# A change to a kernel

A Trainium2 kernel in raw Bass. Each change is traced through the code before it is run; then its result is given, and at the end why.

## The inputs

From the reference program:

~~~python
kernel_name = 'mk_xattn_ffn_d1_seqx_r8_f20e63'
_drawn_inputs = setup_inputs
def setup_inputs(seed: int=0):
    np.random.seed(seed)
    _w = jnp.asarray
    def _rec_inputs():
        import jax
        import jax.numpy as jnp
        _rk = jax.random.key(seed)
        x = -0.0002928 + 1 * jax.random.normal(jax.random.fold_in(_rk, 1), (16, 128, 256), jnp.float32)
        _lenS = 128 - jax.random.randint(jax.random.fold_in(_rk, 7), (16,), 0, max(1, 128 // 4) + 1, jnp.int32)
        _lenS2 = 128 - jax.random.randint(jax.random.fold_in(_rk, 8), (16,), 0, max(1, 128 // 4) + 1, jnp.int32)
        fside_S2_0 = -0.00337071 + 1.01897 * jax.random.normal(jax.random.fold_in(_rk, 11), (128,), jnp.float32)
        _ctx_2048P = jax.random.normal(jax.random.fold_in(_rk, 12), (16, 16, 256), jnp.float32)
        _ctx_2048c = jax.random.dirichlet(jax.random.fold_in(_rk, 512), 0.3 * jnp.ones((16,), jnp.float32), (16, 128))
        _ctx_2048t = jnp.einsum('bsk,bkd->bsd', _ctx_2048c, _ctx_2048P)
        _ctx_2048t = _ctx_2048t * jax.lax.rsqrt(jnp.mean(jnp.square(_ctx_2048t)) + 1e-12) * 0.953939
        ctx_2048 = 0.000675642 + 1.00031 * (_ctx_2048t + 0.3 * jax.random.normal(jax.random.fold_in(_rk, 612), (16, 128, 256), jnp.float32))
        return (x, fside_S2_0, ctx_2048)
    x, fside_S2_0, ctx_2048 = _rec_inputs()
    def _L0_xattn_setup():
        import jax, jax.numpy as jnp
        import numpy as np
        key = jax.random.key(seed)
        ks = jax.random.split(key, 5)
        B, D, L, NH = (2, 128, 256, 8)
        H = D // NH
        return {'v': jax.random.normal(ks[0], (B, D, L), jnp.float32), 'k': jax.random.normal(ks[1], (H, L), jnp.float32) * 0.1, 'bias': jax.random.normal(ks[2], (D,), jnp.float32), 'x1': jax.random.normal(ks[3], (B, D, L), jnp.float32), 'x2': jax.random.normal(ks[4], (B, D, L), jnp.float32), 'num_heads': NH}
    _L0_xattn_all = _L0_xattn_setup()
    _L0_xattn_in = {k: v for k, v in _L0_xattn_all.items() if k in ('k',)}
    del _L0_xattn_all
    def _L0_ffn_setup():
        import jax, jax.numpy as jnp
        import numpy as np
        E, TOPK, H, I = (8, 2, 256, 512)
        SOFTCAP = 30.0
        key = jax.random.key(seed)
        ks = jax.random.split(key, 5)
        s = 1.0 / np.sqrt(H)
        si = 1.0 / np.sqrt(I)
        return {'hidden_states': jax.random.normal(ks[0], (4, 256, H), jnp.float32), 'w_gate': jax.random.normal(ks[1], (H, E), jnp.float32) * s, 'w1': jax.random.normal(ks[2], (E, H, I), jnp.float32) * s, 'w3': jax.random.normal(ks[3], (E, H, I), jnp.float32) * s, 'w2': jax.random.normal(ks[4], (E, I, H), jnp.float32) * si}
    _L0_ffn_all = _L0_ffn_setup()
    _L0_ffn_in = {k: v for k, v in _L0_ffn_all.items() if k in ('w_gate', 'w1', 'w3', 'w2')}
    del _L0_ffn_all
    return {'x': x, 'fside_S2_0': fside_S2_0, 'ctx_2048': ctx_2048, 'L0_xattn_k': _L0_xattn_in['k'], 'L0_ffn_w_gate': _L0_ffn_in['w_gate'], 'L0_ffn_w1': _L0_ffn_in['w1'], 'L0_ffn_w3': _L0_ffn_in['w3'], 'L0_ffn_w2': _L0_ffn_in['w2']}
def setup_inputs(seed=0):
    import zlib
    import numpy as np
    out = dict(_drawn_inputs(seed))
    spreads = {}
    factors = {}
    for name, (base, spread) in spreads.items():
        noise = np.random.default_rng([zlib.crc32(name.encode()), seed]).standard_normal(out[name].shape)
        drawn = base * np.exp(spread * noise) if base else spread * noise
        out[name] = jnp.asarray(drawn.astype(out[name].dtype))
    for name, factor in factors.items():
        out[name] = (out[name] * factor).astype(out[name].dtype)
    return out
~~~

## The kernel

This version passes the check below. Parts that the changes do not touch are left out, as marked.

~~~python
from contextlib import ExitStack
import concourse.bass as bass
from concourse import mybir
P = 128
F32 = mybir.dt.float32
F32R = mybir.dt.float32r
I32 = mybir.dt.int32
ALU = mybir.AluOpType
ACT = mybir.ActivationFunctionType
AX = mybir.AxisListType
LN_EPS = 1e-5
SOFTCAP = 30.0
TOPK = 2
def xattn_ffn_kernel(nc, x, fside, ctx, k, w_gate, w1, w3, w2, out):
    B, D, L = x.shape
    H = k.shape[0]
    NH = D // H
    E = w_gate.shape[1]
    INNER = w1.shape[2]
    LB = L // P
    KB = INNER // P
    TOKENS = B * D
    CAP = TOKENS + P
    TILES = (TOPK * TOKENS + E * (P - 1)) // P
    SPARE = TILES - TOPK * TOKENS // P
    ROW = L + 2
    W_COL, ID_COL = L, L + 1
    CH = 512 // P
    NC = NH // CH
    assert B * NH == P and LB == 2 and NC == 2 and KB * P == 512 and H % 2 == 0
    kpad = nc.dram_tensor("kpad", (H, P + L), F32, kind="Internal").ap()
    regions = nc.dram_tensor("regions", (E * CAP + SPARE * P, ROW), F32, kind="Internal").ap()
    out_rows = out.rearrange("b d l -> (b d) l")
    def head_rows(t, h):
        return bass.AP(tensor=t.tensor, offset=h * (NH * L), ap=[[D * L, B], [L, NH], [1, L]])
    with ExitStack() as es:
        def sb(name, shape, dt=F32, scope=es):
            return scope.enter_context(nc.sbuf_tensor(name, shape, dt))
        def sem(name):
            return es.enter_context(nc.semaphore(name))
        def sems(name, n=2):
            return [sem(f"{name}{i}") for i in range(n)]
        ident = sb("ident", [P, P])
        ones = sb("ones", [P, P])
        earlier = sb("earlier", [P, P])
# ... lines 46 to 51 left out
        region = sb("region", [P, E])
# ... lines 53 to 67 left out
        flip = sb("flip", [P, P])
# ... lines 69 to 75 left out
        skip = sb("skip", [P, L])
        xn = sb("xn", [P, 2, L])
        st2 = sb("st2", [P, 2, 6])
        mv2 = sb("mv2", [P, 2, 2])
        ve2 = sb("ve2", [P, 2, 1])
# ... lines 81 to 86 left out
        tmax = sb("tmax", [P, 2])
        nbias = sb("nbias", [P, 2])
        ex = sb("ex", [P, 2, E])
        esum = sb("esum", [P, 2])
        rsum = sb("rsum", [P, 2])
        prob = sb("prob", [P, 2, E])
        best = sb("best", [P, 2, 8])
        best_at = sb("best_at", [P, 2, 8], mybir.dt.uint32)
# ... lines 95 to 99 left out
        pos = sb("pos", [P, 2, E])
        hpos = sb("hpos", [P, 2, TOPK, E])
        destf = sb("destf", [P, 2, TOPK])
        dest = sb("dest", [P, 4, TOPK], I32)
# ... lines 104 to 129 left out
            hank = sb("hank", [P, H, L], scope=mixing)
# ... lines 131 to 133 left out
            xr = sb("xr", [P, 4, L], scope=mixing)
            cr = sb("cr", [P, 4, L], scope=mixing)
            xhat = sb("xhat", [P, 2, L], scope=mixing)
            u = sb("u", [P, 2, L], scope=mixing)
            toep = sb("toep", [P, 2, L], scope=mixing)
            mixT = sb("mixT", [P, 2, LB, P], scope=mixing)
            base = sb("base", [P, 2, L], scope=mixing)
# ... lines 141 to 143 left out
        bank = [es.enter_context(nc.psum_tensor(f"bank{i}", [P, 512], F32)) for i in range(8)]
        conv_bank = [[bank[2 * m + c] for c in range(NC)] for m in range(LB)]
        vc_bank = bank[4]
        mix_bank = bank[5]
        skip_bank = bank[6]
# ... lines 149 to 163 left out
        s_diag = sem("s_diag")
        s_toepps = sem("s_toepps")
        s_toep = sem("s_toep")
        s_x, s_c = sems("s_x", 4), sems("s_c", 4)
        s_sum1, s_nm1, s_ssq1, s_ve1 = sem("s_sum1"), sem("s_nm1"), sem("s_ssq1"), sem("s_ve1")
        s_rstd1, s_nmr1, s_xhat = sem("s_rstd1"), sem("s_nmr1"), sem("s_xhat")
        s_st2 = sem("s_st2")
        s_u = sem("s_u")
        s_smat = sem("s_smat")
        s_vcps = sem("s_vcps")
        s_vcT = sem("s_vcT")
# ... lines 175 to 177 left out
        s_mixT = sem("s_mixT")
        s_mixps = sem("s_mixps")
        s_skps = sem("s_skps")
        s_skip, s_base = sem("s_skip"), sem("s_base")
        s_xn, s_mv2, s_rstd2, s_mv2a = sem("s_xn"), sem("s_mv2"), sem("s_rstd2"), sem("s_mv2a")
# ... lines 183 to 186 left out
        s_tmax, s_nb, s_ex = sem("s_tmax"), sem("s_nb"), sem("s_ex")
        s_rsum, s_prob = sem("s_rsum"), sem("s_prob")
        s_best, s_best_at, s_best_f = sem("s_best"), sem("s_best_at"), sem("s_best_f")
        s_hot, s_mask = sem("s_hot"), sem("s_mask")
        s_wt, s_msum_a, s_msum, s_rankps = sem("s_wt"), sem("s_msum_a"), sem("s_msum"), sem("s_rankps")
        s_pos, s_hpos, s_destf, s_dest = sem("s_pos"), sem("s_hpos"), sem("s_destf"), sem("s_dest")
# ... lines 193 to 209 left out
        TABLE_STEPS = 14
        def after(eng, s, n):
            if not (isinstance(n, int) and n <= 0):
                eng.wait_ge(s, n)
        def wait_apart(eng, *waits):
            for s, n in waits:
                eng.wait_ge(s, n)
            eng.sem_inc(s_apart[eng.engine], 1)
        def loads(eng, pair, n, q):
            after(eng, pair[q], (n - q) * 8 + 16)
        def scattered(eng, h, h4):
            if not (isinstance(h, int) and h < 0):
                eng.wait_ge(s_scat[h4], (h - h4) * 8 + 32)
        def steps(eng, step, lags, count, unroll=2):
            top = max(lags)
            lo = -(-max(top + 1, 2) // unroll) * unroll
            hi = lo + (count - lo) // unroll * unroll
            def live(t):
                return [0 <= t - g < count for g in lags]
            for t in range(lo):
                step(t, t % unroll, live(t))
            with eng.Fori(lo // unroll, hi // unroll) as i:
                for r in range(unroll):
                    step(i * unroll + r, r, [True] * len(lags))
            for t in range(hi, count + top):
                step(t, t % unroll, live(t))
        NORM, PREPARE, CONVOLVE, TO_ROWS, ROUTE, PLACE, SEND = range(7)
        def landed(eng, ring, h, h4):
            eng.wait_ge(ring[h4], (h - h4) * 4 + 16)
        def fill_behind(eng, part):
            eng.wait_ge(s_tab, 1)
            for e in range(part, E, 2):
                at = eng.value_load(fill_at[0:1, e:e + 1], min_val=e * CAP, max_val=e * CAP + TOKENS)
                eng.dma_start(regions[bass.ds(at, P), :], filler[:, :]).then_inc(s_fill[part], 16)
        CHUNKS = 2 * E
        def high_chunks(act, chunks):
            for n in chunks:
                act.activation(W13h[:, n // 2, n % 2], W13[:, n // 2, n % 2], ACT.Copy).then_inc(s_high, 1)
        def low_chunks(eng, chunks):
            for n in chunks:
                eng.wait_ge(s_high, n + 1)
                eng.tensor_tensor(W13l[:, n // 2, n % 2], W13[:, n // 2, n % 2], W13h[:, n // 2, n % 2].bitcast(F32),
                                  ALU.subtract).then_inc(s_low, 1)
        block = es.enter_context(nc.Block())
        @block.sync
        def _(sp):
            def load_x(h, q):
                after(sp, s_base, h - 3)
                after(sp, s_vcps, h - 3)
                sp.dma_start(xr[:, q, :], head_rows(x, h)).then_inc(s_x[q], 16)
                sp.dma_start(cr[:, q, :], head_rows(ctx, h)).then_inc(s_c[q], 16)
# ... lines 261 to 269 left out
            for n in range(4):
                sp.dma_start(hank[:, n * (H // 4):(n + 1) * (H // 4), :], bass.AP(
                    tensor=kpad.tensor, offset=n * (H // 4) * (P + L) + 1,
                    ap=[[1, P], [P + L, H // 4], [1, L]])).then_inc(s_diag, 16)
                if n == 0:
                    sp.wait_ge(s_diag, 16)
            def load_weights(e, part):
                if part == 0:
                    sp.dma_start(W13[:, bass.ds(e, 1), 0].rearrange("p e c n -> p (e c) n"), bass.AP(
                        tensor=w1.tensor, offset=e * (L * INNER),
                        ap=[[INNER, P], [P * INNER, LB], [1, INNER]])).then_inc(s_w, 16)
                else:
                    sp.dma_start(W13[:, bass.ds(e, 1), 1].rearrange("p e c n -> p (e c) n"), bass.AP(
                        tensor=w3.tensor, offset=e * (L * INNER),
                        ap=[[INNER, P], [P * INNER, LB], [1, INNER]])).then_inc(s_w, 16)
                    sp.dma_start(W2[:, bass.ds(e, 1)].rearrange("p e c n -> p (e c) n"), bass.AP(
                        tensor=w2.tensor, offset=e * (L * INNER),
                        ap=[[L, P], [P * L, KB], [1, L]])).then_inc(s_w, 16)
            def step(t, q, live):
                norm, to_rows = live
                if norm:
                    if not (isinstance(t, int) and t == 0):
                        load_x(t, q)
                    load_weights((t - q % 2) // 2, q % 2)
                if to_rows:
                    h, r = t - TO_ROWS, (q - TO_ROWS) % 2
                    sp.wait_ge(s_xn, h + 1)
                    sp.dma_start(head_rows(out, h), xn[:, r, :]).then_inc(s_xst[r], 16)
            steps(sp, step, [NORM, TO_ROWS], H, 4)
# ... lines 299 to 305 left out
            def tile(s, q, live):
                at = sp.value_load(tile_row[0:1, bass.ds(s, 1)], min_val=0, max_val=E * CAP + (SPARE - 1) * P)
                after(sp, s_meta, s - 1)
                after(sp, s_xTps, s - 1)
                sp.dma_start(xin[:, q, :], regions[bass.ds(at, P), :]).then_inc(s_xin[q], 16)
            steps(sp, tile, [0], TILES)
            for q in range(2):
                sp.wait_ge(s_add[q], (TILES + 1 - q) // 2 * 16)
        @block.gpsimd
        def _(pool):
# ... lines 316 to 342 left out
            LOW_AT = {H + 1: (0, 1), H + 2: (7,), H + 3: (8,), H + 5: (9, 10)}
            def step(t, q4, live):
# ... lines 345 to 347 left out
                def products(h, m):
                    pool.wait_ge(s_vcT, h + 1)
                    after(pool, s_conv, (h - 1) * LB * NC)
                    v = vcT[:, (q4 - PREPARE) % 4, 0, m, :].rearrange("p (b i) -> p i b", i=NH)
                    c = vcT[:, (q4 - PREPARE) % 4, 1, m, :].rearrange("p (b j) -> p b j", j=NH)
                    pool.tensor_tensor(kv[:, r, m],
                                       v.unsqueeze(3).to_broadcast([P, NH, B, NH]),
                                       c.unsqueeze(1).to_broadcast([P, NH, B, NH]),
                                       ALU.mult).then_inc(s_kv, 1)
                if prepare:
                    products(t - PREPARE, 0)
# ... lines 359 to 368 left out
                if send:
# ... lines 370 to 372 left out
                    pool.tensor_copy(rows[:, h4, :, ID_COL],
                                     out_row[:, bass.ds(h, 1)].to_broadcast([P, TOPK])).then_inc(s_id, 1)
                    wait_apart(pool, (s_id, h + 1), (s_dest, routed), (s_wt, routed), (s_rowB, h + 1))
                    for c in range(TOPK):
                        pool.indirect_dma_start(
# ... lines 378 to 385 left out
            def tile(s, q4, live):
                q = q4 % 2
                added = [] if isinstance(s, int) and s == 0 else [(s_add[1 - q], (s - 1 - (1 - q)) * 8 + 16)]
                wait_apart(pool, (s_ys, s + 1), (s_meta, s + 1), *added)
                pool.indirect_dma_start(
                    out=out_rows, out_offset=bass.IndirectOffsetOnAxis(ap=idx[q4][:, :], axis=0),
                    in_=ys[q][:, :], in_offset=None, bounds_check=TOKENS - 1, oob_is_err=False,
                    compute_op=ALU.add).then_inc(s_add[q], 16)
            steps(pool, tile, [0], TILES, 4)
        @block.scalar
        def _(act):
# ... lines 397 to 400 left out
            act.wait_ge(s_bias_ps, 1)
            act.activation(bias_pp[:, :], mix_bank[:, 0:H], ACT.Copy).then_inc(s_bias_pp, 1)
            act.wait_ge(s_bias_pp, 1)
            act.wait_ge(s_consts, 3)
            def step(t, q4, live):
# ... lines 406 to 408 left out
                if prepare:
                    h = t - PREPARE
                    act.wait_ge(s_vcps, h + 1)
                    after(act, s_z, (h - 3) * LB * NC)
                    act.activation(vcT[:, (q4 - PREPARE) % 4].rearrange("p a m t -> p (a m t)"), vc_bank[:, :], ACT.Copy).then_inc(s_vcT, 1)
                if gate:
                    h = t - ROUTE
                    act.wait_ge(s_xT2ps, h + 1)
                    after(act, s_logit, h - 1)
                    act.activation(xT2[:, q].rearrange("p m t -> p (m t)"), gate_bank[:, 0:L], ACT.Copy).then_inc(s_xT2, 1)
                    act.wait_ge(s_rowA, h + 1)
                    act.activation(rows[:, q4, 1, 0:L], rows[:, q4, 0, 0:L], ACT.Copy).then_inc(s_rowB, 1)
                if isinstance(t, int) and t == H + 3:
                    act.wait_ge(s_mixT, H * LB)
                    high_chunks(act, range(8, 9))
                if norm:
                    h = t
                    landed(act, s_x, h, q4)
                    act.activation(junk[:, :], xr[:, q4, :], ACT.Copy, accum_out=sum1[:, q, :]).then_inc(s_sum1, 1)
                    act.wait_ge(s_sum1, h + 1)
                    act.activation(nm1[:, q, :], sum1[:, q, :], ACT.Copy, scale=-1.0 / L).then_inc(s_nm1, 1)
                if gate:
                    h = t - ROUTE
                    act.wait_ge(s_logit, h + 1)
                    act.activation(th[:, q, :], gate_bank[:, L:L + E], ACT.Tanh, scale=1.0 / SOFTCAP).then_inc(s_th, 1)
                if isinstance(t, int) and t >= H:
                    if t == H:
                        act.wait_ge(s_w, 3 * E * 16)
                        act.wait_ge(s_toepps, H // 2)
                        high_chunks(act, range(0, 2))
                    if t == H + 1:
                        act.wait_ge(s_toepps, H)
                        high_chunks(act, range(2, 4))
                    if t == H + 2:
                        act.wait_ge(s_conv, H * LB * NC)
                        high_chunks(act, range(4, 8))
                if norm:
# ... lines 446 to 449 left out
                    act.wait_ge(s_ssq1, h + 1)
                    act.activation(ve1[:, q, :], ssq1[:, q, :], ACT.Copy, bias=LN_EPS, scale=1.0 / L).then_inc(s_ve1, 1)
                if prepare:
                    h = t - PREPARE
                    after(act, s_skps, h - 1)
                    act.activation(skip_mat[:, r, :], same_b[:, :, :].rearrange("p b j -> p (b j)"), ACT.Copy,
                                   scale=bias_pp[:, bass.ds(h, 1)]).then_inc(s_smat, 1)
                if gate and q == 1:
                    h = t - ROUTE
# ... lines 459 to 462 left out
                if norm:
                    h = t
                    act.wait_ge(s_rstd1, h + 1)
                    act.activation(nmr1[:, q, :], nm1[:, q, :], ACT.Copy, scale=rstd1[:, q, :]).then_inc(s_nmr1, 1)
                    act.wait_ge(s_nmr1, h + 1)
                    after(act, s_vcps, h - 1)
                    after(act, s_u, h - 1)
                    act.activation(xhat[:, q, :], xr[:, q4, :], ACT.Identity, bias=nmr1[:, q, :],
                                   scale=rstd1[:, q, :]).then_inc(s_xhat, 1)
                if to_rows:
                    h, h4 = t - TO_ROWS, (q4 - TO_ROWS) % 4
                    act.wait_ge(s_mv2, h + 1)
                    act.activation(nm2[:, r, :], mv2[:, r, 0:1], ACT.Copy, scale=-1.0).then_inc(s_nm2, 1)
                if to_rows:
                    h, h4 = t - TO_ROWS, (q4 - TO_ROWS) % 4
                    act.wait_ge(s_nm2, h + 1)
                    act.wait_ge(s_rstd2, h + 1)
                    act.activation(nmr2[:, r, :], nm2[:, r, :], ACT.Copy, scale=rstd2[:, r, :]).then_inc(s_nmr2, 1)
                    act.wait_ge(s_nmr2, h + 1)
                    act.wait_ge(s_xn, h + 1)
                    scattered(act, h - 4, h4)
                    act.activation(rows[:, h4, 0, 0:L], xn[:, r, :], ACT.Identity, bias=nmr2[:, r, :],
                                   scale=rstd2[:, r, :]).then_inc(s_rowA, 1)
                if prepare:
                    h = t - PREPARE
                    act.wait_ge(s_toepps, h + 1)
                    after(act, s_conv, (h - 1) * LB * NC)
                    act.activation(toep[:, r, :], skip_bank[:, L:2 * L], ACT.Copy).then_inc(s_toep, 1)
            steps(act, step, [NORM, PREPARE, TO_ROWS, ROUTE], H, 4)
            act.activation(silu0[:, :], neg_half[:, :], ACT.Silu)
            act.wait_ge(s_base, H)
            act.wait_ge(s_mixps, H)
            act.wait_ge(s_u, H)
            high_chunks(act, range(9, CHUNKS))
            fill_behind(act, 1)
            def tile(s, q4, live):
                q = q4 % 2
                now_x, now_h, now_y = live
                if now_x:
                    act.wait_ge(s_xTps, s + 1)
                    after(act, s_h3, s - 1)
                    after(act, s_xTl, s - 1)
                    act.activation(xTh[:, q].rearrange("p m t -> p (m t)"), xT_bank[:, 0:L], ACT.Copy).then_inc(s_xT, 1)
                if now_h:
                    n, r = s - 1, 1 - q
# ... lines 508 to 520 left out
        def _(dve):
            dve.memset(kin[:, 0:P], 0.0).then_inc(s_kzero, 1)
            dve.wait_ge(s_consts, 3)
            dve.tensor_copy(region[:, :], region_i[:, :]).then_inc(s_setup, 1)
            dve.tensor_copy(expert[:, :], expert_i[:, :]).then_inc(s_setup, 1)
            dve.tensor_copy(head_f[:, :], head_i[:, :]).then_inc(s_setup, 1)
# ... lines 527 to 533 left out
            dve.scalar_tensor_tensor(row0[:, :], pid_bf[:, :], float(D - NH), pid_f[:, :], ALU.mult,
                                     ALU.add).then_inc(s_setup, 1)
            dve.wait_ge(s_setup, 8)
            dve.tensor_scalar(out_row[:, :], head_f[:, :], row0[:, :], None, ALU.add).then_inc(s_setup, 1)
            def z_bank(h, h4, m, c):
                n = (m * NC + c)
                dve.wait_ge(s_conv, h * (LB * NC) + n + 1)
                cb = vcT[:, h4, 1, m, :].rearrange("p (b i) -> p i b", i=NH)[:, c * CH:(c + 1) * CH, :]
                dve.tensor_tensor(z[:, m, c * CH:(c + 1) * CH, :].rearrange("p i (b j) -> p i b j", b=B),
                                  conv_bank[m][c][:, :].rearrange("p (i b j) -> p i b j", i=CH, b=B),
                                  cb.unsqueeze(3).to_broadcast([P, CH, B, NH]), ALU.mult).then_inc(s_z, 1)
            def sum_i(h, q, m):
                dve.wait_ge(s_z, h * (LB * NC) + (m + 1) * NC)
                after(dve, s_mixps, h - 1)
                dve.tensor_reduce(mixT[:, q, m, :], z[:, m, :, :].rearrange("p i t -> p t i"), AX.X,
                                  ALU.add).then_inc(s_mixT, 1)
            LOW_AT = {H + 1: (2,), H + 2: range(3, 7)}
            def step(t, q4, live):
                prepare, convolve, to_rows, route, place = live
                q = q4 % 2
                r = 1 - q
                route = route and q == 1
                place = place and q == 0
                if to_rows:
                    z_bank(t - TO_ROWS, (q4 - TO_ROWS) % 4, 1, 1)
                if place:
                    h, a = t - PLACE, (q4 - PLACE) % 4 // 2
                    dve.wait_ge(s_mask, h + 1)
                    dve.tensor_tensor(msum_a[:, :], msum[:, a, :], mask[:, 0, :], ALU.add).then_inc(s_msum_a, 2)
                if to_rows:
                    sum_i(t - TO_ROWS, r, 1)
                if place:
                    h, a = t - PLACE, (q4 - PLACE) % 4 // 2
                    dve.wait_ge(s_msum_a, h + 1)
                    dve.tensor_tensor(msum[:, 1 - a, :], msum_a[:, :], mask[:, 1, :], ALU.add).then_inc(s_msum, 2)
                if prepare:
                    h, h4 = t - PREPARE, (q4 - PREPARE) % 4
                    dve.wait_ge(s_xhat, h + 1)
                    landed(dve, s_c, h, h4)
                    after(dve, s_skps, h - 1)
                    dve.tensor_tensor(u[:, r, :], xhat[:, r, :], cr[:, h4, :], ALU.mult).then_inc(s_u, 1)
                if convolve:
                    z_bank(t - CONVOLVE, (q4 - CONVOLVE) % 4, 0, 0)
                if place:
                    h = t - PLACE
                    dve.wait_ge(s_rankps, h + 1)
                    dve.tensor_tensor(pos[:, :, :], mix_bank[:, L:L + 2 * E].rearrange("p (a e) -> p a e", a=2),
                                      region[:, :].unsqueeze(1).to_broadcast([P, 2, E]), ALU.add).then_inc(s_pos, 2)
                if route:
                    h = t - ROUTE
                    dve.wait_ge(s_th, h + 1)
                    dve.tensor_reduce(tmax[:, :], th[:, :, :], AX.X, ALU.max).then_inc(s_tmax, 2)
                if to_rows:
                    h = t - TO_ROWS
                    dve.wait_ge(s_mixps, h + 1)
                    dve.wait_ge(s_base, h + 1)
                    after(dve, s_rowA, h - 1)
                    if not (isinstance(h, int) and h < 2):
                        loads(dve, s_xst, h - 2, r)
                    dve.tensor_tensor(xn[:, r, :], mix_bank[:, 0:L], base[:, r, :], ALU.add).then_inc(s_xn, 1)
                if place:
                    h = t - PLACE
                    dve.wait_ge(s_pos, h + 1)
                    dve.tensor_tensor(hpos[:, :, :, :], hot[:, :, :, :],
                                      pos[:, :, :].unsqueeze(2).to_broadcast([P, 2, TOPK, E]),
                                      ALU.mult).then_inc(s_hpos, 2)
                if route:
                    h = t - ROUTE
                    dve.wait_ge(s_tmax, h + 1)
                    dve.tensor_scalar(nbias[:, :], tmax[:, :], -SOFTCAP, None, ALU.mult).then_inc(s_nb, 2)
                if to_rows:
                    h = t - TO_ROWS
                    dve.wait_ge(s_xn, h + 1)
                    dve.bn_stats(st2[:, r, :], xn[:, r, :]).then_inc(s_st2, 1)
                if place:
                    h = t - PLACE
                    dve.wait_ge(s_hpos, h + 1)
                    dve.tensor_reduce(destf[:, :, :], hpos[:, :, :, :], AX.X, ALU.add).then_inc(s_destf, 2)
                if convolve:
                    z_bank(t - CONVOLVE, (q4 - CONVOLVE) % 4, 0, 1)
                if place:
                    h, h4 = t - PLACE, (q4 - PLACE) % 4
                    dve.wait_ge(s_destf, h + 1)
                    dve.tensor_copy(dest[:, h4 - 1:h4 + 1, :], destf[:, :, :]).then_inc(s_dest, 2)
                if route:
                    h = t - ROUTE
                    dve.wait_ge(s_ex, h + 1)
                    dve.reciprocal(rsum[:, :], esum[:, :]).then_inc(s_rsum, 2)
                if to_rows:
                    h = t - TO_ROWS
                    wait_apart(dve, (s_st2, h + 1))
                    dve.bn_aggr(mv2[:, r, :], st2[:, r, :]).then_inc(s_mv2, 1)
                if route:
                    h = t - ROUTE
                    dve.wait_ge(s_rsum, h + 1)
                    dve.tensor_tensor(prob[:, :, :], ex[:, :, :], rsum[:, :].unsqueeze(2).to_broadcast([P, 2, E]),
                                      ALU.mult).then_inc(s_prob, 2)
                if to_rows:
                    h = t - TO_ROWS
                    dve.wait_ge(s_mv2, h + 1)
                    dve.tensor_scalar(ve2[:, r, :], mv2[:, r, 1:2], LN_EPS, None, ALU.add).then_inc(s_mv2a, 1)
                if isinstance(t, int):
                    low_chunks(dve, LOW_AT.get(t, ()))
                if convolve:
                    h, h4 = t - CONVOLVE, (q4 - CONVOLVE) % 4
                    landed(dve, s_x, h, h4)
                    dve.wait_ge(s_skps, h + 1)
                    dve.wait_ge(s_toep, h + 1)
                    dve.tensor_tensor(skip[:, :], skip_bank[:, 0:L], cr[:, h4, :], ALU.mult).then_inc(s_skip, 1)
                if route:
                    h = t - ROUTE
                    wait_apart(dve, (s_prob, h + 1))
                    for a in range(2):
                        dve.max(best[:, a, :], prob[:, a, :]).then_inc(s_best, 1)
                if convolve:
                    h, h4 = t - CONVOLVE, (q4 - CONVOLVE) % 4
                    dve.wait_ge(s_skip, h + 1)
                    dve.tensor_tensor(base[:, q, :], skip[:, :], xr[:, h4, :], ALU.add).then_inc(s_base, 1)
                if route:
                    h = t - ROUTE
                    wait_apart(dve, (s_best, h + 1))
                    for a in range(2):
                        dve.max_index(best_at[:, a, :], best[:, a, :], prob[:, a, :]).then_inc(s_best_at, 1)
                if convolve:
                    sum_i(t - CONVOLVE, q, 0)
                if route:
                    h = t - ROUTE
                    dve.wait_ge(s_best_at, h + 1)
                    dve.tensor_copy(best_f[:, :, :], best_at[:, :, 0:TOPK]).then_inc(s_best_f, 2)
                if route:
                    h = t - ROUTE
                    dve.wait_ge(s_best_f, h + 1)
                    dve.tensor_tensor(hot[:, :, :, :], best_f[:, :, :].unsqueeze(3).to_broadcast([P, 2, TOPK, E]),
                                      expert[:, :].unsqueeze(1).unsqueeze(1).to_broadcast([P, 2, TOPK, E]),
                                      ALU.is_equal).then_inc(s_hot, 2)
                    dve.tensor_copy(rows[:, q4 - 1:q4 + 1, :, W_COL], best[:, :, 0:TOPK]).then_inc(s_wt, 2)
                if convolve:
                    z_bank(t - CONVOLVE, (q4 - CONVOLVE) % 4, 1, 0)
                if route:
                    h = t - ROUTE
                    dve.wait_ge(s_hot, h + 1)
                    after(dve, s_rankps, h - 1)
                    dve.tensor_tensor(mask[:, :, :], hot[:, :, 0, :], hot[:, :, 1, :], ALU.add).then_inc(s_mask, 2)
            steps(dve, step, [PREPARE, CONVOLVE, TO_ROWS, ROUTE, PLACE], H, 4)
            chain = [0]
            def link(ins):
                ins.then_inc(s_tab, 1)
                chain[0] += 1
                dve.wait_ge(s_tab, chain[0])
            dve.wait_ge(s_cnt, 1)
            cnt = skip_bank[0:1, 0:E]
            link(dve.tensor_tensor(fill_at[:, :], cnt, region[0:1, :], ALU.add))
            link(dve.tensor_scalar(nt_i[:, :], cnt, float(P - 1), None, ALU.add))
            link(dve.tensor_scalar(nt_s[:, :], nt_i[:, :], P.bit_length() - 1, None, ALU.logical_shift_right))
            link(dve.tensor_copy(nt[:, :], nt_s[:, :]))
            link(dve.tensor_tensor_scan(upto[:, :], one_row[:, :], nt[:, :], 0.0, ALU.mult, ALU.add))
            link(dve.tensor_tensor(past[:, :, :], tile_f[:, :].unsqueeze(2).to_broadcast([1, TILES, E]),
                                   upto[:, :].unsqueeze(1).to_broadcast([1, TILES, E]), ALU.is_ge))
            link(dve.tensor_tensor(past_nt[:, :, :], past[:, :, :],
                                   nt[:, :].unsqueeze(1).to_broadcast([1, TILES, E]), ALU.mult))
            link(dve.tensor_reduce(eid[:, :], past[:, :, :], AX.X, ALU.add))
            link(dve.tensor_reduce(first[:, :], past_nt[:, :, :], AX.X, ALU.add))
            link(dve.tensor_scalar(tile_expert[:, :], eid[:, :], float(E - 1), None, ALU.min))
            link(dve.tensor_tensor(inside[:, :], tile_f[:, :], first[:, :], ALU.subtract))
# ... lines 698 to 702 left out
            def tile(s, q4, live):
# ... lines 704 to 722 left out
                if now_h:
# ... lines 724 to 726 left out
                    after(dve, s_gTps, n - 1)
                    dve.tensor_tensor(gated[:, r, :], act1[:, r, :], h3_bank[r][:, :], ALU.mult).then_inc(s_gated, 1)
            steps(dve, tile, [0, 1, 2], TILES, 4)
        @block.tensor
        def _(pe):
            pe.wait_ge(s_consts, 3)
            pe.wait_ge(s_bias, 16)
            pe.transpose(mix_bank[:, 0:H], bias_rows[:, :, :].rearrange("h b i -> h (b i)"),
                         ident[0:H, 0:H]).then_inc(s_bias_ps, 1)
            pe.wait_ge(s_wg, 16)
            pe.wait_ge(s_bias_pp, 1)
            def conv(h, q, m, c):
                after(pe, s_z, (h - 1) * (LB * NC) + m * NC + c + 1)
                for n in range(m + 1):
                    mm = pe.matmul(conv_bank[m][c][:, :],
                                   toep[:, q, (m - n) * P:(m - n + 1) * P],
                                   kv[:, q, n, c * CH:(c + 1) * CH].rearrange("p i b j -> p (i b j)"),
                                   start=(n == 0), stop=(n == m))
                mm.then_inc(s_conv, 1)
            def step(t, q4, live):
                prepare, convolve, to_rows, gate, place = live
                q = q4 % 2
                r = 1 - q
                place = place and q == 0
                if prepare:
                    h, h4 = t - PREPARE, (q4 - PREPARE) % 4
                    pe.wait_ge(s_xhat, h + 1)
                    landed(pe, s_c, h, h4)
                    after(pe, s_vcT, h)
                    for a, src in ((0, xhat[:, r, :]), (1, cr[:, h4, :])):
                        for m in range(LB):
                            mm = pe.transpose(vc_bank[:, (a * LB + m) * P:(a * LB + m + 1) * P],
                                              src[:, m * P:(m + 1) * P], ident[:, :])
                    mm.then_inc(s_vcps, 1)
                if gate:
                    h, h4 = t - ROUTE, (q4 - ROUTE) % 4
                    pe.wait_ge(s_rowA, h + 1)
                    after(pe, s_th, h)
                    for m in range(LB):
                        mm = pe.transpose(gate_bank[:, m * P:(m + 1) * P], rows[:, h4, 0, m * P:(m + 1) * P], ident[:, :])
                    mm.then_inc(s_xT2ps, 1)
                if convolve:
                    h = t - CONVOLVE
                    pe.wait_ge(s_kv, (h + 1) * LB)
                    pe.wait_ge(s_toep, h + 1)
                    conv(h, q, 0, 0)
                if gate:
                    h = t - ROUTE
                    pe.wait_ge(s_xT2, h + 1)
                    for m in range(LB):
                        mm = pe.matmul(gate_bank[:, L:L + E], xT2[:, q, m, :], wg[:, m, :],
                                       start=(m == 0), stop=(m == LB - 1))
                    mm.then_inc(s_logit, 1)
                if place:
                    h, a = t - PLACE, (q4 - PLACE) % 4 // 2
                    pe.wait_ge(s_mask, h + 1)
                    after(pe, s_msum, h - 1)
                    pe.wait_ge(s_xn, h + 2 if gate else h + 1)
                    both = mix_bank[:, L:L + 2 * E].rearrange("p (a e) -> p a e", a=2)
                    pe.matmul(both, earlier[:, :], mask[:, :, :], start=True, stop=False)
                    pe.matmul(both, ones[:, :], msum[:, a, :].unsqueeze(1).to_broadcast([P, 2, E]), start=False, stop=False)
                    pe.matmul(mix_bank[:, L + E:L + 2 * E], ones[:, :], mask[:, 0, :], start=False,
                              stop=True).then_inc(s_rankps, 2)
                if convolve:
                    conv(t - CONVOLVE, q, 0, 1)
                if to_rows:
                    h = t - TO_ROWS
                    pe.wait_ge(s_mixT, (h + 1) * LB)
                    after(pe, s_xn, h)
                    after(pe, s_pos, h - 1 - q)
                    for m in range(LB):
                        mm = pe.transpose(mix_bank[:, m * P:(m + 1) * P], mixT[:, r, m, :], ident[:, :])
                    mm.then_inc(s_mixps, 1)
                if convolve:
                    conv(t - CONVOLVE, q, 1, 0)
                    conv(t - CONVOLVE, q, 1, 1)
                if prepare:
                    h = t - PREPARE
                    pe.wait_ge(s_u, h + 1)
                    after(pe, s_skip, h)
                    pe.wait_ge(s_smat, h + 1)
                    pe.matmul(skip_bank[:, 0:L], skip_mat[:, r, :], u[:, r, :], start=True, stop=True).then_inc(s_skps, 1)
                    after(pe, s_toep, h)
                    if isinstance(h, int) and h < 4:
                        pe.wait_ge(s_diag, 16 if h == 0 else 4 * 16)
                    pe.matmul(skip_bank[:, L:2 * L], flip[:, :], hank[:, bass.ds(h, 1), :].rearrange("p a l -> p (a l)"),
                              start=True, stop=True).then_inc(s_toepps, 1)
            steps(pe, step, [PREPARE, CONVOLVE, TO_ROWS, ROUTE, PLACE], H, 4)
            pe.wait_ge(s_msum, H)
            pe.wait_ge(s_pos, H)
            pe.matmul(skip_bank[:, 0:E], ones[:, :], msum[:, H // 2 % 2, :], start=True, stop=True).then_inc(s_cnt, 1)
            pe.wait_ge(s_w, 3 * E * 16)
            pe.wait_ge(s_low, CHUNKS)
            pe.wait_ge(s_tab, TABLE_STEPS)
            pe.wait_ge(s_z, H * LB * NC)
            def products(out, r, e, which):
                for m in range(LB):
                    high = W13h[:, bass.ds(e, 1), which, m, :]
                    low = W13l[:, bass.ds(e, 1), which, m, :]
                    for x_part, w_part in ((xTh, high), (xTh, low), (xTl, high)):
                        mm = pe.matmul(out, x_part[:, r, m, :], w_part,
                                       start=(m == 0 and w_part is high and x_part is xTh),
                                       stop=(m == LB - 1 and x_part is xTl))
                return mm
            def tile(s, q4, live):
                q = q4 % 2
                now_x, now_h, now_y = live
                if now_x:
                    loads(pe, s_xin, s, q)
                    after(pe, s_xTl, s)
                    for m in range(LB):
                        mm = pe.transpose(xT_bank[:, m * P:(m + 1) * P], xin[:, q, m * P:(m + 1) * P], ident[:, :])
                    mm.then_inc(s_xTps, 1)
                if now_h:
                    n, r = s - 1, 1 - q
# ... lines 842 to 846 left out
                if now_y:
# ... lines 848 to 850 left out
                    for m in range(KB):
                        mm = pe.transpose(gT_bank[:, m * P:(m + 1) * P], gated[:, q, m * P:(m + 1) * P], ident[:, :])
                    mm.then_inc(s_gTps, 1)
                if now_h:
                    n, r = s - 1, 1 - q
                    after(pe, s_gated, n - 1)
                    products(h3_bank[r][:, :], r, e, 1).then_inc(s_h3, 1)
                if now_y:
# ... lines 859 to 862 left out
                    for m in range(KB):
                        mm = pe.matmul(y_bank[q][:, 0:L], gT[:, q, m, :],
                                       W2[:, bass.ds(e, 1), m, :], start=(m == 0), stop=(m == KB - 1))
                    mm.then_inc(s_y, 1)
            steps(pe, tile, [0, 1, 2], TILES, 4)
_INS = ['x', 'fside_S2_0', 'ctx_2048', 'L0_xattn_k', 'L0_ffn_w_gate', 'L0_ffn_w1', 'L0_ffn_w3', 'L0_ffn_w2']
_OUTS = [((16, 128, 256), 'float32')]
def kernel(**inputs):
# ... lines 871 to 876 left out
    for name in _INS:
        a = _np.ascontiguousarray(inputs[name])
        arrays[f"in_{name}_dram"] = a
        args.append(nc.dram_tensor(f"in_{name}_dram", a.shape, _mybir.dt.from_np(a.dtype), kind="ExternalInput").ap())
    for i, (shape, dtype) in enumerate(_OUTS):
        dt = _mybir.dt.from_np(_np.dtype(dtype))
        args.append(nc.dram_tensor(f"out_{i}_dram", shape, dt, kind="ExternalOutput").ap())
# ... lines 884 to 888 left out
~~~

## The check

Each version is built for the chip and then run in the instruction-level simulator with its race detector on. The run must end, and the outputs must be finite and agree with the reference within bounds. A version can fail by a data race, a semaphore race, a deadlock, NaN or inf, wrong values, a read of memory that it has not written, or a refusal by the build. The simulator fills memory that was never written with NaN and refuses most reads of bytes that still belong to an earlier tile.

## Change 1, to the kernel above

~~~diff
--- before.py
+++ after.py
@@ -487,7 +487,7 @@
                     h = t - PREPARE
                     act.wait_ge(s_toepps, h + 1)
                     after(act, s_conv, (h - 1) * LB * NC)
-                    act.activation(toep[:, r, :], skip_bank[:, L:2 * L], ACT.Copy).then_inc(s_toep, 1)
+                    act.activation(toep[:, r, :], vc_bank[:, 0:L], ACT.Copy).then_inc(s_toep, 1)
             steps(act, step, [NORM, PREPARE, TO_ROWS, ROUTE], H, 4)
             act.activation(silu0[:, :], neg_half[:, :], ACT.Silu)
             act.wait_ge(s_base, H)
@@ -574,11 +574,6 @@
                     dve.tensor_tensor(u[:, r, :], xhat[:, r, :], cr[:, h4, :], ALU.mult).then_inc(s_u, 1)
                 if convolve:
                     z_bank(t - CONVOLVE, (q4 - CONVOLVE) % 4, 0, 0)
-                if place:
-                    h = t - PLACE
-                    dve.wait_ge(s_rankps, h + 1)
-                    dve.tensor_tensor(pos[:, :, :], mix_bank[:, L:L + 2 * E].rearrange("p (a e) -> p a e", a=2),
-                                      region[:, :].unsqueeze(1).to_broadcast([P, 2, E]), ALU.add).then_inc(s_pos, 2)
                 if route:
                     h = t - ROUTE
                     dve.wait_ge(s_th, h + 1)
@@ -591,6 +586,61 @@
                     if not (isinstance(h, int) and h < 2):
                         loads(dve, s_xst, h - 2, r)
                     dve.tensor_tensor(xn[:, r, :], mix_bank[:, 0:L], base[:, r, :], ALU.add).then_inc(s_xn, 1)
+                if route:
+                    h = t - ROUTE
+                    dve.wait_ge(s_tmax, h + 1)
+                    dve.tensor_scalar(nbias[:, :], tmax[:, :], -SOFTCAP, None, ALU.mult).then_inc(s_nb, 2)
+                if to_rows:
+                    h = t - TO_ROWS
+                    dve.wait_ge(s_xn, h + 1)
+                    dve.bn_stats(st2[:, r, :], xn[:, r, :]).then_inc(s_st2, 1)
+                if convolve:
+                    z_bank(t - CONVOLVE, (q4 - CONVOLVE) % 4, 0, 1)
+                if route:
+                    h = t - ROUTE
+                    dve.wait_ge(s_ex, h + 1)
+                    dve.reciprocal(rsum[:, :], esum[:, :]).then_inc(s_rsum, 2)
+                if to_rows:
+                    h = t - TO_ROWS
+                    wait_apart(dve, (s_st2, h + 1))
+                    dve.bn_aggr(mv2[:, r, :], st2[:, r, :]).then_inc(s_mv2, 1)
+                if route:
+                    h = t - ROUTE
+                    dve.wait_ge(s_rsum, h + 1)
+                    dve.tensor_tensor(prob[:, :, :], ex[:, :, :], rsum[:, :].unsqueeze(2).to_broadcast([P, 2, E]),
+                                      ALU.mult).then_inc(s_prob, 2)
+                if to_rows:
+                    h = t - TO_ROWS
+                    dve.wait_ge(s_mv2, h + 1)
+                    dve.tensor_scalar(ve2[:, r, :], mv2[:, r, 1:2], LN_EPS, None, ALU.add).then_inc(s_mv2a, 1)
+                if isinstance(t, int):
+                    low_chunks(dve, LOW_AT.get(t, ()))
+                if convolve:
+                    h, h4 = t - CONVOLVE, (q4 - CONVOLVE) % 4
+                    landed(dve, s_x, h, h4)
+                    dve.wait_ge(s_skps, h + 1)
+                    dve.tensor_tensor(skip[:, :], skip_bank[:, 0:L], cr[:, h4, :], ALU.mult).then_inc(s_skip, 1)
+                if route:
+                    h = t - ROUTE
+                    wait_apart(dve, (s_prob, h + 1))
+                    for a in range(2):
+                        dve.max(best[:, a, :], prob[:, a, :]).then_inc(s_best, 1)
+                if convolve:
+                    h, h4 = t - CONVOLVE, (q4 - CONVOLVE) % 4
+                    dve.wait_ge(s_skip, h + 1)
+                    dve.tensor_tensor(base[:, q, :], skip[:, :], xr[:, h4, :], ALU.add).then_inc(s_base, 1)
+                if place:
+                    h = t - PLACE
+                    dve.wait_ge(s_rankps, h + 1)
+                    dve.tensor_tensor(pos[:, :, :], mix_bank[:, L:L + 2 * E].rearrange("p (a e) -> p a e", a=2),
+                                      region[:, :].unsqueeze(1).to_broadcast([P, 2, E]), ALU.add).then_inc(s_pos, 2)
+                if route:
+                    h = t - ROUTE
+                    wait_apart(dve, (s_best, h + 1))
+                    for a in range(2):
+                        dve.max_index(best_at[:, a, :], best[:, a, :], prob[:, a, :]).then_inc(s_best_at, 1)
+                if convolve:
+                    sum_i(t - CONVOLVE, q, 0)
                 if place:
                     h = t - PLACE
                     dve.wait_ge(s_pos, h + 1)
@@ -599,65 +649,6 @@
                                       ALU.mult).then_inc(s_hpos, 2)
                 if route:
                     h = t - ROUTE
-                    dve.wait_ge(s_tmax, h + 1)
-                    dve.tensor_scalar(nbias[:, :], tmax[:, :], -SOFTCAP, None, ALU.mult).then_inc(s_nb, 2)
-                if to_rows:
-                    h = t - TO_ROWS
-                    dve.wait_ge(s_xn, h + 1)
-                    dve.bn_stats(st2[:, r, :], xn[:, r, :]).then_inc(s_st2, 1)
-                if place:
-                    h = t - PLACE
-                    dve.wait_ge(s_hpos, h + 1)
-                    dve.tensor_reduce(destf[:, :, :], hpos[:, :, :, :], AX.X, ALU.add).then_inc(s_destf, 2)
-                if convolve:
-                    z_bank(t - CONVOLVE, (q4 - CONVOLVE) % 4, 0, 1)
-                if place:
-                    h, h4 = t - PLACE, (q4 - PLACE) % 4
-                    dve.wait_ge(s_destf, h + 1)
-                    dve.tensor_copy(dest[:, h4 - 1:h4 + 1, :], destf[:, :, :]).then_inc(s_dest, 2)
-                if route:
-                    h = t - ROUTE
-                    dve.wait_ge(s_ex, h + 1)
-                    dve.reciprocal(rsum[:, :], esum[:, :]).then_inc(s_rsum, 2)
-                if to_rows:
-                    h = t - TO_ROWS
-                    wait_apart(dve, (s_st2, h + 1))
-                    dve.bn_aggr(mv2[:, r, :], st2[:, r, :]).then_inc(s_mv2, 1)
-                if route:
-                    h = t - ROUTE
-                    dve.wait_ge(s_rsum, h + 1)
-                    dve.tensor_tensor(prob[:, :, :], ex[:, :, :], rsum[:, :].unsqueeze(2).to_broadcast([P, 2, E]),
-                                      ALU.mult).then_inc(s_prob, 2)
-                if to_rows:
-                    h = t - TO_ROWS
-                    dve.wait_ge(s_mv2, h + 1)
-                    dve.tensor_scalar(ve2[:, r, :], mv2[:, r, 1:2], LN_EPS, None, ALU.add).then_inc(s_mv2a, 1)
-                if isinstance(t, int):
-                    low_chunks(dve, LOW_AT.get(t, ()))
-                if convolve:
-                    h, h4 = t - CONVOLVE, (q4 - CONVOLVE) % 4
-                    landed(dve, s_x, h, h4)
-                    dve.wait_ge(s_skps, h + 1)
-                    dve.wait_ge(s_toep, h + 1)
-                    dve.tensor_tensor(skip[:, :], skip_bank[:, 0:L], cr[:, h4, :], ALU.mult).then_inc(s_skip, 1)
-                if route:
-                    h = t - ROUTE
-                    wait_apart(dve, (s_prob, h + 1))
-                    for a in range(2):
-                        dve.max(best[:, a, :], prob[:, a, :]).then_inc(s_best, 1)
-                if convolve:
-                    h, h4 = t - CONVOLVE, (q4 - CONVOLVE) % 4
-                    dve.wait_ge(s_skip, h + 1)
-                    dve.tensor_tensor(base[:, q, :], skip[:, :], xr[:, h4, :], ALU.add).then_inc(s_base, 1)
-                if route:
-                    h = t - ROUTE
-                    wait_apart(dve, (s_best, h + 1))
-                    for a in range(2):
-                        dve.max_index(best_at[:, a, :], best[:, a, :], prob[:, a, :]).then_inc(s_best_at, 1)
-                if convolve:
-                    sum_i(t - CONVOLVE, q, 0)
-                if route:
-                    h = t - ROUTE
                     dve.wait_ge(s_best_at, h + 1)
                     dve.tensor_copy(best_f[:, :, :], best_at[:, :, 0:TOPK]).then_inc(s_best_f, 2)
                 if route:
@@ -669,6 +660,14 @@
                     dve.tensor_copy(rows[:, q4 - 1:q4 + 1, :, W_COL], best[:, :, 0:TOPK]).then_inc(s_wt, 2)
                 if convolve:
                     z_bank(t - CONVOLVE, (q4 - CONVOLVE) % 4, 1, 0)
+                if place:
+                    h = t - PLACE
+                    dve.wait_ge(s_hpos, h + 1)
+                    dve.tensor_reduce(destf[:, :, :], hpos[:, :, :, :], AX.X, ALU.add).then_inc(s_destf, 2)
+                if place:
+                    h, h4 = t - PLACE, (q4 - PLACE) % 4
+                    dve.wait_ge(s_destf, h + 1)
+                    dve.tensor_copy(dest[:, h4 - 1:h4 + 1, :], destf[:, :, :]).then_inc(s_dest, 2)
                 if route:
                     h = t - ROUTE
                     dve.wait_ge(s_hot, h + 1)
@@ -752,7 +751,7 @@
                     h, h4 = t - PREPARE, (q4 - PREPARE) % 4
                     pe.wait_ge(s_xhat, h + 1)
                     landed(pe, s_c, h, h4)
-                    after(pe, s_vcT, h)
+                    after(pe, s_toep, h)
                     for a, src in ((0, xhat[:, r, :]), (1, cr[:, h4, :])):
                         for m in range(LB):
                             mm = pe.transpose(vc_bank[:, (a * LB + m) * P:(a * LB + m + 1) * P],
@@ -777,40 +776,41 @@
                         mm = pe.matmul(gate_bank[:, L:L + E], xT2[:, q, m, :], wg[:, m, :],
                                        start=(m == 0), stop=(m == LB - 1))
                     mm.then_inc(s_logit, 1)
+                if convolve:
+                    conv(t - CONVOLVE, q, 0, 1)
+                if to_rows:
+                    h = t - TO_ROWS
+                    pe.wait_ge(s_mixT, (h + 1) * LB)
+                    after(pe, s_xn, h)
+                    after(pe, s_pos, h - 3 + q)
+                    for m in range(LB):
+                        mm = pe.transpose(mix_bank[:, m * P:(m + 1) * P], mixT[:, r, m, :], ident[:, :])
+                    mm.then_inc(s_mixps, 1)
+                if convolve:
+                    conv(t - CONVOLVE, q, 1, 0)
                 if place:
                     h, a = t - PLACE, (q4 - PLACE) % 4 // 2
                     pe.wait_ge(s_mask, h + 1)
                     after(pe, s_msum, h - 1)
-                    pe.wait_ge(s_xn, h + 2 if gate else h + 1)
+                    pe.wait_ge(s_xn, h + 1 + to_rows + gate)
                     both = mix_bank[:, L:L + 2 * E].rearrange("p (a e) -> p a e", a=2)
                     pe.matmul(both, earlier[:, :], mask[:, :, :], start=True, stop=False)
                     pe.matmul(both, ones[:, :], msum[:, a, :].unsqueeze(1).to_broadcast([P, 2, E]), start=False, stop=False)
                     pe.matmul(mix_bank[:, L + E:L + 2 * E], ones[:, :], mask[:, 0, :], start=False,
                               stop=True).then_inc(s_rankps, 2)
                 if convolve:
-                    conv(t - CONVOLVE, q, 0, 1)
-                if to_rows:
-                    h = t - TO_ROWS
-                    pe.wait_ge(s_mixT, (h + 1) * LB)
-                    after(pe, s_xn, h)
-                    after(pe, s_pos, h - 1 - q)
-                    for m in range(LB):
-                        mm = pe.transpose(mix_bank[:, m * P:(m + 1) * P], mixT[:, r, m, :], ident[:, :])
-                    mm.then_inc(s_mixps, 1)
-                if convolve:
-                    conv(t - CONVOLVE, q, 1, 0)
                     conv(t - CONVOLVE, q, 1, 1)
                 if prepare:
                     h = t - PREPARE
+                    pe.wait_ge(s_vcT, h + 1)
+                    if isinstance(h, int) and h < 4:
+                        pe.wait_ge(s_diag, 16 if h == 0 else 4 * 16)
+                    pe.matmul(vc_bank[:, 0:L], flip[:, :], hank[:, bass.ds(h, 1), :].rearrange("p a l -> p (a l)"),
+                              start=True, stop=True).then_inc(s_toepps, 1)
                     pe.wait_ge(s_u, h + 1)
                     after(pe, s_skip, h)
                     pe.wait_ge(s_smat, h + 1)
                     pe.matmul(skip_bank[:, 0:L], skip_mat[:, r, :], u[:, r, :], start=True, stop=True).then_inc(s_skps, 1)
-                    after(pe, s_toep, h)
-                    if isinstance(h, int) and h < 4:
-                        pe.wait_ge(s_diag, 16 if h == 0 else 4 * 16)
-                    pe.matmul(skip_bank[:, L:2 * L], flip[:, :], hank[:, bass.ds(h, 1), :].rearrange("p a l -> p (a l)"),
-                              start=True, stop=True).then_inc(s_toepps, 1)
             steps(pe, step, [PREPARE, CONVOLVE, TO_ROWS, ROUTE, PLACE], H, 4)
             pe.wait_ge(s_msum, H)
             pe.wait_ge(s_pos, H)
~~~

### Trace

1. Hunks in order.
 - ACT `toep` copy: source moves from `skip_bank[:, L:2*L]` to `vc_bank[:, 0:L]` (bank 4).
 - DVE: the `pos` block leaves its early place and lands after `base`; `hpos` follows `sum_i(.., 0)`; `destf` and `dest` follow `z_bank(.., 1, 0)`. `skip` loses `wait_ge(s_toep, h + 1)`.
 - PE prepare: `after(pe, s_vcT, h)` becomes `after(pe, s_toep, h)`.
 - PE: the place group moves behind the `mix_bank` transposes and `conv(1, 0)`; its `s_xn` bound becomes `h + 1 + to_rows + gate`; the transposes' `s_pos` bound becomes `h - 3 + q`.
 - PE: the flip matmul now writes `vc_bank[:, 0:L]`, after `s_vcT >= h + 1`, ahead of the skip matmul.

2. Bank 4 over one head. Transposes for head h fill 512 columns and raise `s_vcps`. ACT copies all 512 and raises `s_vcT`. PE waits `s_vcT >= h + 1`, then overwrites columns 0 to 255. ACT waits `s_toepps >= h + 1` and reads them. The next transposes wait `s_toep >= h`, the count after head h-1's read. First trip, t=1, h=0: the `s_toep` wait is void and the bank is free. Loop trip t=8, h=7: `s_toep >= 7`. Last, t=16, h=15: 15, then `s_vcT >= 16`. Every write and read alternates behind a wait. The flip matmul has `start=True`, and 256 fp32 columns fit the bank. The operands are legal.

3. Does PE now wait on something later than itself? At step t it needs toep(t-2), the last item of ACT step t-1. That item needs `s_toepps` t-1 (end of PE step t-1) and xn, mv2 and rstd2 of head t-4. Those DVE items sit in step t-1 and need `s_mixps` t-3, issued by PE in step t-1, and conv(0,0) and (0,1), also step t-1. In the odd steps `rsum` needs `s_ex`, which follows `s_nb`, issued earlier on DVE. The convolve block already required `s_toep` at this same count. No edge returns to PE step t in the printed lines. The Pool lines making rstd2 are partly left out, so only their printed neighbours are checked.

4. Skip bank. With columns L:2L unused, the one writer is the skip matmul behind `after(pe, s_skip, h)`, and the reader waits `s_skps >= h + 1`. The dropped `s_toep` wait guarded against ACT and PE sharing the bank, and neither does so now. The final count matmul waits `s_pos >= 16`, issued at t=20, long after skip(15) at t=17.

5. Place bound. Place runs at even t, h=t-5. PE has just issued transposes for head t-3, whose xn brings `s_xn` to t-2. At t=6: 1+1+1+1 = 4. At t=16: 11+3 = 14. At t=18: 13+3 = 16. At t=20 neither flag is live: 15+1 = 16. Each bound covers the last xn read, so no xn read overlaps the PE write in bank 5. DVE reaches xn(t-3) using conv(0,0) and mixps, both ahead of place on PE; no cycle.

6. Pos bound. After place at even t, `s_pos` is t-4. Odd t: newest place is t-1, count t-5, and `h - 3 + q` = t-6+1 = t-5. Even t: newest is t-2, count t-6, and the bound is t-6. At t=7 that gives 2, matching the first place. The three place matmuls stay adjacent, so no transpose clears their bits between; the Trainium skill's PSUM page says `first_mm` clears bits, not data, and xn has been read anyway.

7. DVE reorder. Place is even and route odd, so they never share a step. `s_pos`, `s_hpos`, `s_destf` waits travel with their blocks. Is `mask` or `msum` overwritten under PE? mask at t+1 waits `s_rankps >= t-4`, exactly place t's count. `dest` reuse is still ordered through `scattered`, rowA, route and mask. Pool send at step t waits for DVE step t, which needs PE step t and no later kv.

8. `s_toepps` formerly followed the skip matmul; now it precedes it. Who relied on that? ACT `high_chunks(0, 2)` and `(2, 4)` wait 8 and 16. A chunk is LB*512 = 1024 elements, so four chunks match `hank`'s 16*256 = 4096, which the flip matmul reads. Their layout lines are left out; chunks 4 to 7 wait for all convs (step 17, past skip matmul 15), and chunks 9 up wait `s_base` 16, which implies `s_skps` 16. The counts fit the intended overlay.

9. Startup: `s_diag` waits moved with the flip matmul, for heads 0 to 3. Adding a bool to a loop expression behaves as adding 1 in ordinary Python.

10. No fault found. The riskiest access is the flip matmul over `vc_bank` columns still being copied, closed by `pe.wait_ge(s_vcT, h + 1)`; next is the place write beside xn, closed by the `s_xn` bound. The remaining doubt lies in the unprinted Pool order and buffer layout. The forecast is a pass.

Verdict before the run: it passes the check (chance of passing: 86 in 100).

### Result

The version passed the check.

## Why change 1 passed

A near version failed with a data race:

~~~text
PsumBankConflict: PSUM bank conflict (core 0): Activation READ(bank6) and the earlier PE WRITE(bank6) both use PSUM bank 6, partitions 0-31, and nothing orders them: the earlier instruction is PE instruction #7 and engine Activation is only synchronized with PE instructions through #6.
Prior Instruction I-2634 :  PE Matmult wait:S[s_smat]>=1 out=[dt.float32@bank6_set:[[512, 128], [1, 256]]] in=[dt.float32@u_set:[[512, 128], [1, 256]], dt.float32@skip_mat_set:[[256, 128], [1, 128]]] start_tensor_calc=True stop_tensor_calc=True tile_size=(128, 128) tile_position=(0, 0)  update:S[s_skps]++1
[cut]
~~~

From that version to this one:

~~~diff
--- before.py
+++ after.py
@@ -488,5 +488,5 @@
                     act.wait_ge(s_toepps, h + 1)
                     after(act, s_conv, (h - 1) * LB * NC)
-                    act.activation(toep[:, r, :], skip_bank[:, L:2 * L], ACT.Copy).then_inc(s_toep, 1)
+                    act.activation(toep[:, r, :], vc_bank[:, 0:L], ACT.Copy).then_inc(s_toep, 1)
             steps(act, step, [NORM, PREPARE, TO_ROWS, ROUTE], H, 4)
             act.activation(silu0[:, :], neg_half[:, :], ACT.Silu)
@@ -620,5 +620,4 @@
                     landed(dve, s_x, h, h4)
                     dve.wait_ge(s_skps, h + 1)
-                    dve.wait_ge(s_toep, h + 1)
                     dve.tensor_tensor(skip[:, :], skip_bank[:, 0:L], cr[:, h4, :], ALU.mult).then_inc(s_skip, 1)
                 if route:
@@ -753,5 +752,5 @@
                     pe.wait_ge(s_xhat, h + 1)
                     landed(pe, s_c, h, h4)
-                    after(pe, s_vcT, h)
+                    after(pe, s_toep, h)
                     for a, src in ((0, xhat[:, r, :]), (1, cr[:, h4, :])):
                         for m in range(LB):
@@ -784,5 +783,5 @@
                     pe.wait_ge(s_mixT, (h + 1) * LB)
                     after(pe, s_xn, h)
-                    after(pe, s_pos, h - 2 + q)
+                    after(pe, s_pos, h - 3 + q)
                     for m in range(LB):
                         mm = pe.transpose(mix_bank[:, m * P:(m + 1) * P], mixT[:, r, m, :], ident[:, :])
@@ -804,9 +803,8 @@
                 if prepare:
                     h = t - PREPARE
-                    after(pe, s_toep, h)
-                    after(pe, s_skip, h)
+                    pe.wait_ge(s_vcT, h + 1)
                     if isinstance(h, int) and h < 4:
                         pe.wait_ge(s_diag, 16 if h == 0 else 4 * 16)
-                    pe.matmul(skip_bank[:, L:2 * L], flip[:, :], hank[:, bass.ds(h, 1), :].rearrange("p a l -> p (a l)"),
+                    pe.matmul(vc_bank[:, 0:L], flip[:, :], hank[:, bass.ds(h, 1), :].rearrange("p a l -> p (a l)"),
                               start=True, stop=True).then_inc(s_toepps, 1)
                     pe.wait_ge(s_u, h + 1)
~~~

The weakest place is the `toep` copy, because `s_toepps` now rises before the skip matmul. In the near version the flip matmul wrote `skip_bank[:, L:2 * L]` first, then the skip matmul wrote `skip_bank[:, 0:L]`. ACT waited only for `s_toepps >= h + 1`, so its read of bank 6 met the skip matmul unordered. The message names that writer: PE #7, `wait:S[s_smat]>=1`, `update:S[s_skps]++1`; #6 is likely the flip matmul. Disjoint columns do not help: the PSUM page and the message both count bank and quadrant.

The first kernel issued the skip matmul before the flip matmul, so `s_toepps` covered both. Here the copy reads `vc_bank[:, 0:L]`. `pe.wait_ge(s_vcT, h + 1)` orders the flip write after ACT's 512-column copy, and `after(pe, s_toep, h)` holds the next transposes until the `toep` read is done. Bank 6 has no ACT reader in the loop, so DVE needs only `s_skps`.

The near version's `s_pos` bound, `h - 2 + q`, is a second fault by the code, which the run shown stopped too early to reach. At t=5 it asks for 1 while the first place matmuls stand behind that wait, which would deadlock. This version asks for `h - 3 + q`, 0 there.

On a chip. No chip run of this version is shown, and a pass in the simulator leaves that open.

The trace in hindsight. The forecast was right. Steps 2 and 4 decided it: bank 4 alternates behind `s_vcT`, `s_toepps` and `s_toep`, and bank 6 loses its ACT reader. Step 6 recounts correctly: t-5 at odd t, t-6 at even t, 2 at t=7. Step 4 is false in "guarded against ACT and PE sharing the bank": `dve.wait_ge(s_toep, h + 1)` held DVE's read of `skip_bank` until the flip matmul's write and ACT's read were over. Its "neither does so now" is too wide for PE, whose skip matmul still writes bank 6; `s_skps` and `s_skip` order that write with DVE's read. Step 8 asked who relied on the old order of `s_toepps` and listed the weight chunks but not the `toep` copy, the reader that failed in the near version. Steps 3, 7 and 8 leaned partly on left-out Pool or layout lines; the pass settles those doubts for the simulator only.

To carry over. When two matmuls into one PSUM bank are swapped, check each reader that waits only on the semaphore of the one now issued first: it no longer covers the other write, even at disjoint columns. When a producer moves behind a wait on its own consumer's count, recount that bound for odd and even trips.
